# A change to a kernel

A Trainium2 kernel in raw Bass. Each change is traced through the code before it is run; then its result is given, and at the end why.

## The inputs

The reference program's inputs, by name, type and shape:

~~~text
L0_attn_x: float32 [2, 2048, 256]
L0_attn_wq: float32 [256, 256]
L0_attn_bq: float32 [256]
L0_attn_wu: float32 [256, 256]
L0_attn_bu: float32 [256]
L0_ffn_ln_gamma: float32 [256]
L0_ffn_ln_beta: float32 [256]
L0_ffn_fc1_q: int32 [256, 1024]
L0_ffn_fc1_scales: float32 [2, 1024]
L0_ffn_fc1_bias: float32 [1024]
L0_ffn_fc2_q: int32 [1024, 256]
L0_ffn_fc2_scales: float32 [8, 256]
L0_ffn_fc2_bias: float32 [256]
~~~

## The kernel

This version passes the check below. Parts that the changes do not touch are left out, as marked.

~~~python
import concourse.bass as bass
from concourse import mybir
from contextlib import ExitStack
COMMON_MAX_LIMIT = 60.0
def attention_times_ffn_gate(
    nc: bass.Bass,
    x: bass.AP,
    wqT: bass.AP,
    bq: bass.AP,
    wuT: bass.AP,
    bu: bass.AP,
    ln_gamma: bass.AP,
# ... lines 13 to 22 left out
):
# ... lines 24 to 28 left out
    AX = mybir.AxisListType
    P = 128
    ROWS, EMB = x.shape
    HD = 16
    CH = EMB // HD
    GROUPS = ROWS // P
    TOK = P * CH
    GPS = 4
    SETS = GROUPS // GPS
    SR = GPS * P
    EH = EMB // P
    F = fc1_q.shape[1]
    FC = F // P
    FB = EMB
    EPS = 1e-5
    SCALE = float(EMB) ** -0.5
    LN_STEPS = 30
    NB = 3
    QT = 512
    QS = TOK // QT
    VW = 32
    STACK_DMAS = 6
    GEN_DMAS = 5
# ... lines 52 to 59 left out
    with ctx:
        def sb(name, shape, dt=fp32):
            return ctx.enter_context(nc.sbuf_tensor(name, shape, dt))
        def sem(name):
            return ctx.enter_context(nc.semaphore(name))
# ... lines 65 to 67 left out
        keys = [sb("keys0", [P, TOK], f32r)]
        queries = [sb("queries0", [P, TOK], f32r)]
        with ExitStack() as ffn:
            w1_hi = ffn.enter_context(nc.sbuf_tensor("w1_hi", [P, EH, F], f32r))
            w1_lo = ffn.enter_context(nc.sbuf_tensor("w1_lo", [P, EH, F], f32r))
            hT_hi = ffn.enter_context(nc.sbuf_tensor("hT_hi", [P, EH * SR], f32r))
            hT_lo = ffn.enter_context(nc.sbuf_tensor("hT_lo", [P, EH * SR], f32r))
            y_more = ffn.enter_context(nc.sbuf_tensor("y_more", [P, 4, SR], fp32))
        keys += [sb(f"keys{b}", [P, TOK], f32r) for b in range(1, NB)]
        queries += [sb(f"queries{b}", [P, TOK], f32r) for b in range(1, NB)]
        with ExitStack() as ffn:
            y_part = ffn.enter_context(nc.sbuf_tensor("y_part", [P, SR], fp32))
            y_sum = ffn.enter_context(nc.sbuf_tensor("y_sum", [P, SR], fp32))
        values = [sb(f"values{b}", [P, CH, VW]) for b in range(NB)]
        w2 = sb("w2", [P, FC, EMB])
        wq_sb = sb("wq_sb", [P, EH, EMB])
        wu_sb = sb("wu_sb", [P, EH, EMB])
        bq_b = sb("bq_b", [P, EMB])
        bu_b = sb("bu_b", [P, EMB])
# ... lines 87 to 94 stand in the diff
        ident = sb("ident", [P, P])
        ones_row = sb("ones_row", [1, P])
        x_in = sb("x_in", [P, GPS, EMB])
        xn = sb("xn", [P, GPS, EMB])
        hn = sb("hn", [P, GPS, EMB])
        xnT = sb("xnT", [P, EH * SR])
        hT = sb("hT", [P, EH * SR])
        q_tile = sb("q_tile", [P, GPS, EMB])
        q_sq = sb("q_sq", [P, GPS * EMB])
        qT_hi = sb("qT_hi", [P, EH, GPS, P], f32r)
        qT_lo = sb("qT_lo", [P, EH, GPS, P], f32r)
        stats = sb("stats", [P, GPS, 6])
        mu = sb("mu", [P, GPS])
        ve = sb("ve", [P, GPS])
        rs = sb("rs", [P, GPS])
        nt = sb("nt", [P, GPS])
        norm2 = sb("norm2", [P, GROUPS * CH])
        shift = sb("shift", [P, GROUPS * CH])
        nmax = sb("nmax", [P, 1])
        top = sb("top", [1, 1])
        flag = sb("flag", [1, 1], i32)
        y_tiles = [y_more[:, f, :] for f in range(4)] + [ring[:, f * SR:(f + 1) * SR] for f in range(2 * FC - 4)]
        yT = [y_tiles[:FC], y_tiles[FC:]]
        st1 = q_rows[:, 0:EH * F].bitcast(i32)
        st1f = q_rows[:, EH * F:2 * EH * F]
        st2 = q_rows[:, 2 * EH * F:3 * EH * F].bitcast(i32)
        st2s = q_rows[:, 3 * EH * F:4 * EH * F]
        acc_sb = xnT[:, 0:QT]
        x_re = [x_in[:, 0, :], x_in[:, 1, :]]
        attn = [x_in[:, 2, :], x_in[:, 3, :]]
        attnT = hT[:, 0:EH * P].rearrange("p (h n) -> p h n", h=EH)
        s_sb = [xn[:, 0, :], xn[:, 1, :]]
        res = [xn[:, 2, :], xn[:, 3, :]]
        rden = hn[:, 0, 0:CH].rearrange("p (c q) -> p c q", c=CH // QS)
        neg = hn[:, 2:4, :].rearrange("p a b -> p (a b)")
        neg_hi = qT_hi[:, 0, :, :].rearrange("p a b -> p (a b)")
# ... lines 131 to 136 stand in the diff
        columns_loaded = sem("columns_loaded")
        w1_loaded = sem("w1_loaded")
        w2_loaded = sem("w2_loaded")
        wu_loaded = sem("wu_loaded")
        w1_ready = sem("w1_ready")
        w2_ready = sem("w2_ready")
        b2_halved = sem("b2_halved")
        consts_ready = sem("consts_ready")
        pool_step = sem("pool_step")
# ... lines 146 to 150 left out
        hT_in_psum = sem("hT_in_psum")
# ... lines 152 to 154 left out
        q_tile_ready = sem("q_tile_ready")
        q_rows_saved = sem("q_rows_saved")
        q_sq_ready = sem("q_sq_ready")
        norm2_ready = sem("norm2_ready")
        qT_in_psum = sem("qT_in_psum")
        qT_hi_ready = sem("qT_hi_ready")
        qT_lo_ready = sem("qT_lo_ready")
        qT_saved = sem("qT_saved")
        fc1_in_psum = sem("fc1_in_psum")
        y_part_ready = sem("y_part_ready")
        y_sum_ready = sem("y_sum_ready")
        y_ready = sem("y_ready")
# ... lines 167 to 172 stand in the diff
        fc2_in_psum = sem("fc2_in_psum")
        z_added = sem("z_added")
        gate_ready = sem("gate_ready")
        shift_step = sem("shift_step")
        shift_pe = sem("shift_pe")
        flag_ready = sem("flag_ready")
        shift_ready = sem("shift_ready")
        neg_ready = sem("neg_ready")
        shift_saved = sem("shift_saved")
        gen_loaded = sem("gen_loaded")
        gen_scored = sem("gen_scored")
        gen_reduced = sem("gen_reduced")
# ... lines 185 to 201 left out
        def after(eng, s, count):
            if not isinstance(count, int) or count > 0:
                eng.wait_ge(s, count)
# ... lines 205 to 218 left out
        def _(sp):
# ... lines 220 to 222 left out
            def save_qT(s):
                sp.wait_ge(qT_hi_ready, s + 1)
                for h in range(EH):
                    sp.dma_start(qT_w[s, h, 0], qT_hi[:, h, :, :].bitcast(fp32)).then_inc(qT_saved, 16)
                sp.wait_ge(qT_lo_ready, s + 1)
                for h in range(EH):
                    sp.dma_start(qT_w[s, h, 1], qT_lo[:, h, :, :].bitcast(fp32)).then_inc(qT_saved, 16)
            def load_stack(g, b, s_done):
                sp.dma_start(keys[b][0:32, :].bitcast(fp32).rearrange("p (h n) -> p h n", h=EH), qT_r[g]).then_inc(s_done, 16)
                sp.dma_start(keys[b][32:64, :].bitcast(fp32).rearrange("p (h n) -> p h n", h=EH), qT_r[g]).then_inc(s_done, 16)
                sp.dma_start(queries[b][0:32, :].bitcast(fp32).rearrange("p (h n) -> p h n", h=EH), qT_r[g]).then_inc(s_done, 16)
                sp.dma_start(queries[b][32:48, :].bitcast(fp32).rearrange("p (h n) -> p h n", h=EH), qT_r[g, 16:32]).then_inc(s_done, 16)
                sp.dma_start(queries[b][48:64, :].bitcast(fp32).rearrange("p (h n) -> p h n", h=EH), qT_r[g, 0:16]).then_inc(s_done, 16)
            def first_phase(s, odd, first, last):
                if not last:
# ... lines 238 to 247 stand in the diff
            sp.dma_start(bu_b[:, :], bu[None, :].to_broadcast([P, EMB])).then_inc(wu_loaded, 16)
            sp.dma_start(wu_sb[:, :, :], wuT.rearrange("(k p) n -> p k n", p=P)).then_inc(wu_loaded, 16)
            all_sets(sp, first_phase)
            sp.wait_ge(qT_saved, SETS * 2 * EH * 16)
            sp.wait_ge(consts_ready, 1)
            sp.wait_ge(flag_ready, 1)
            wide = sp.value_load(flag[0:1, 0:1])
            with sp.If(wide):
                load_stack(0, 0, gen_loaded)
                with sp.Fori(1, GROUPS) as g:
                    sp.wait_ge(gen_scored, g * (2 * CH))
                    load_stack(g, 0, gen_loaded)
                sp.wait_ge(gen_scored, GROUPS * 2 * CH)
# ... lines 261 to 264 left out
            sp.wait_ge(neg_ready, 2)
            sp.dma_start(sh_w[0], neg_hi.bitcast(fp32).rearrange("p (b r) -> p b r", b=4)).then_inc(shift_saved, 16)
            sp.dma_start(sh_w[1], neg_lo.bitcast(fp32).rearrange("p (b r) -> p b r", b=4)).then_inc(shift_saved, 16)
            sp.wait_ge(shift_saved, 32)
            for g in range(NB):
                sp.dma_start(queries[g][64:66, :].bitcast(fp32), sh_r[g]).then_inc(stack_loaded[g], 16)
            sp.wait_ge(xn_ready, SETS)
            def attention(g, u, first, last):
                sp.dma_start(x_re[u % 2], x_grp[g]).then_inc(x_reloaded[u % 2], 16)
                if not last:
                    sp.wait_ge(scored, (g + 1) * (2 * CH))
                    load_stack(g + NB, u % NB, stack_loaded[u % NB])
                    sp.dma_start(queries[u % NB][64:66, :].bitcast(fp32), sh_r[g + NB]).then_inc(stack_loaded[u % NB], 16)
# ... lines 278 to 288 left out
            sp.wait_ge(res_ready, GROUPS)
            sp.dma_start(out_grp[GROUPS - 1], res[(GROUPS - 1) % 2]).then_inc(stored[(GROUPS - 1) % 2], 16)
            for b in range(2):
                sp.wait_ge(stored[b], 16 * GROUPS // 2)
        @block.gpsimd
        def _(pool):
            pool.dma_start(b1_c[:, :], fc1_bias).then_inc(columns_loaded, 16)
            pool.dma_start(s1_c[:, :, :], fc1_scales).then_inc(columns_loaded, 16)
            pool.dma_start(gamma_c[:, :], ln_gamma).then_inc(columns_loaded, 16)
            pool.dma_start(beta_c[:, :], ln_beta).then_inc(columns_loaded, 16)
            pool.memset(ident[:, :], 0.0).then_inc(pool_step, 1)
            pool.wait_ge(pool_step, 1)
            pool.affine_select(out=ident[:, :], in_=ident[:, :], compare_op=ALU.not_equal, fill=1.0,
                               base=0, pattern=[[-1, P]], channel_multiplier=1).then_inc(pool_step, 1)
            pool.memset(ones_row[:, :], 1.0).then_inc(pool_step, 1)
            def seed_gate(s):
                after(pool, xn_ready, s + 1)
                pool.tensor_tensor(gate[:, bass.ds(s * (GPS * EMB), GPS * EMB)].rearrange("p (g e) -> p g e", g=GPS),
                                   xn[:, :, :], b2_b[:, :].unsqueeze(1).to_broadcast([P, GPS, EMB]),
                                   ALU.add).then_inc(gate_seeded, 1)
            def first_phase(s, odd, first, last):
                after(pool, q_tile_ready, s + 1)
                after(pool, norm2_ready, s)
                pool.tensor_tensor(q_sq[:, :], q_tile[:, :, :].rearrange("p g e -> p (g e)"),
                                   q_tile[:, :, :].rearrange("p g e -> p (g e)"), ALU.mult).then_inc(q_sq_ready, 1)
                if first:
                    pool.wait_ge(w1_ready, 1)
                    pool.wait_ge(w2_ready, 1)
                pool.tensor_copy(q_rows[:, bass.ds(s * (GPS * EMB), GPS * EMB)],
# ... lines 318 to 325 stand in the diff
            pool.wait_ge(pool_step, 4)
            pool.memset(keys[0][64:66, :].bitcast(fp32), 1.0).then_inc(consts_ready, 1)
            pool.wait_ge(consts_ready, 1)
            all_sets(pool, first_phase)
            def build_values(g, b):
                after(pool, pv_done, (g - (NB - 1)) * CH)
                pool.tensor_copy(values[b][:, :, 0:HD].rearrange("p (h c) d -> p h c d", h=EH),
                                 q_rows[:, bass.ds(g * EMB, EMB)].rearrange("p (h d c) -> p h c d", h=EH, d=HD))\
                    .then_inc(values_ready, 1)
            def finish(g, b, n):
                pool.wait_ge(s_ready, n)
                after(pool, stored[b], (g - b) * 8)
                pool.tensor_tensor(res[b], s_sb[b], gate[:, bass.ds(g * EMB, EMB)], ALU.mult).then_inc(gated, 1)
                pool.wait_ge(gated, n + 1)
                pool.wait_ge(x_reloaded[b], (g - b) * 8 + 16)
                pool.tensor_tensor(res[b], res[b], x_re[b], ALU.add).then_inc(res_ready, 1)
            pool.wait_ge(y_ready, SETS * FC)
            pool.wait_ge(fc2_in_psum, SETS - 1)
            pool.wait_ge(q_rows_saved, SETS)
            pool.wait_ge(gate_seeded, SETS)
            for b in range(1, NB):
                pool.memset(keys[b][:, :].bitcast(fp32), 0.0)
                last = pool.memset(queries[b][:, :].bitcast(fp32), 0.0)
            for b in range(NB):
                last = pool.memset(values[b][:, :, :], 0.0)
            last.then_inc(late_consts, 1)
            pool.wait_ge(late_consts, 1)
            for b in range(NB):
                last = pool.memset(values[b][:, :, HD:HD + 1], 1.0)
            last.then_inc(pool_step, 1)
            pool.wait_ge(pool_step, 5)
            for b in range(1, NB):
                last = pool.memset(keys[b][64:66, :].bitcast(fp32), 1.0)
            last.then_inc(late_consts, 1)
            pool.wait_ge(late_consts, 2)
            pool.wait_ge(hn_ready, SETS)
            pool.wait_ge(q_rows_saved, SETS)
            build_values(0, 0)
            build_values(1, 1)
            pool.wait_ge(gate_ready, SETS)
# ... lines 366 to 379 left out
            finish(GROUPS - 1, (GROUPS - 1) % 2, GROUPS)
        @block.scalar
        def _(act):
            def turn_xn(s):
                act.wait_ge(xnT_in_psum, s + 1)
                act.activation(xnT[:, :], PA[:, :], ACT.Copy).then_inc(xnT_ready, 1)
            def round_h(s):
                act.wait_ge(hT_ready, s + 1)
                after(act, fc1_in_psum, s * FC)
                act.activation(hT_hi[:, :], hT[:, :], ACT.Copy).then_inc(hT_hi_ready, 1)
            def silu_gate(s):
                act.wait_ge(z_added, s + 1)
                part = gate[:, bass.ds(s * (GPS * EMB), GPS * EMB)]
                act.activation(part, part, ACT.Silu).then_inc(gate_ready, 1)
# ... lines 394 to 400 stand in the diff
                        after(act, fc2_in_psum, s - 1 if isinstance(s, int) else 0)
                    act.activation(yT[odd][f], y_sum[:, :], ACT.Silu).then_inc(y_ready, 1)
                    if f == 0:
                        act.wait_ge(qT_in_psum, s + 1)
                        after(act, qT_saved, s * (2 * EH * 16))
                        act.activation(qT_hi[:, :, :, :].rearrange("p h g r -> p (h g r)"), PB[:, :], ACT.Copy)\
                            .then_inc(qT_hi_ready, 1)
                    if f == 5 and not last:
                        turn_xn(s + 1)
                if not last:
# ... lines 411 to 418 stand in the diff
            silu_gate(SETS - 1)
            def attention(g, u, first, last):
                for c in range(CH):
                    for h in range(2):
                        half = (u * CH + c) * 2 + h
                        act.wait_ge(scored, g * (2 * CH) + (2 * c + h + 1))
                        if h == 0:
                            after(act, pv_done, g * CH + (c - (NB - 1)))
                        at = ((u * CH + c) % NB) * QS * QT + h * 2 * QT
                        act.activation(ring[:, at:at + 2 * QT], score_ps[half % NB][:, :], ACT.Exp,
                                       scale=SCALE).then_inc(exped, 1)
            act.wait_ge(fc2_in_psum, SETS)
            all_groups(act, attention)
        @block.vector
        def _(dve):
            def layer_norm(s):
                step = [0]
                def link(ins):
                    step[0] += 1
                    ins.then_inc(ln_step, 1)
                    dve.wait_ge(ln_step, s * LN_STEPS + step[0])
                dve.wait_ge(x_loaded, s * 16 + 16)
                for n, (src, dst, done) in enumerate(((x_in, xn, xn_ready), (xn, hn, hn_ready))):
                    for g in range(GPS):
                        last = dve.bn_stats(stats[:, g, :], src[:, g, :])
                    link(last)
                    dve.tensor_tensor(mu[:, :], stats[:, :, 1], stats[:, :, 4], ALU.add)
                    dve.tensor_tensor(nt[:, :], stats[:, :, 1], stats[:, :, 4], ALU.subtract)
                    link(dve.tensor_tensor(ve[:, :], stats[:, :, 2], stats[:, :, 5], ALU.add))
                    dve.tensor_scalar(mu[:, :], mu[:, :], 0.5, None, ALU.mult)
                    dve.scalar_tensor_tensor(out=nt[:, :], in0=nt[:, :], scalar=0.25, in1=nt[:, :],
                                             op0=ALU.mult, op1=ALU.mult)
                    link(dve.tensor_scalar(ve[:, :], ve[:, :], 1.0 / EMB, EPS, ALU.mult, ALU.add))
                    link(dve.tensor_tensor(ve[:, :], ve[:, :], nt[:, :], ALU.add))
                    yield
                    link(dve.tensor_scalar(rs[:, :].bitcast(i32), ve[:, :].bitcast(i32), 1, None,
                                           ALU.logical_shift_right))
                    link(dve.tensor_scalar(rs[:, :].bitcast(i32), rs[:, :].bitcast(i32), -1.0, float(0x5F3759DF),
                                           ALU.mult, ALU.add))
                    for _ in range(3):
                        link(dve.scalar_tensor_tensor(out=nt[:, :], in0=rs[:, :], scalar=-0.5, in1=rs[:, :],
                                                      op0=ALU.mult, op1=ALU.mult))
# ... lines 461 to 466 stand in the diff
                        after(dve, gate_seeded, s)
                    for g in range(GPS):
                        last = dve.tensor_scalar(dst[:, g, :], src[:, g, :], mu[:, g:g + 1], rs[:, g:g + 1],
                                                 ALU.subtract, ALU.mult)
                    last.then_inc(done, 1)
                    if n == 0:
                        dve.wait_ge(xn_ready, s + 1)
                    yield
                assert step[0] == LN_STEPS
            def turn_h(s):
                dve.wait_ge(hT_in_psum, s + 1)
                for h in range(EH):
                    last = dve.tensor_scalar(hT[:, h * SR:(h + 1) * SR], PB[:, h * SR:(h + 1) * SR],
                                             gamma_c[:, h:h + 1], beta_c[:, h:h + 1], ALU.mult, ALU.add)
                last.then_inc(hT_ready, 1)
            def split_h(s):
                dve.wait_ge(hT_hi_ready, s + 1)
                dve.wait_ge(hT_ready, s + 1)
                dve.tensor_tensor(hT_lo[:, :], hT[:, :], hT_hi[:, :].bitcast(fp32), ALU.subtract)\
# ... lines 486 to 492 stand in the diff
                dve.wait_ge(gate_seeded, s + 1)
# ... lines 494 to 507 stand in the diff
                after(dve, qT_in_psum, s)
                dve.tensor_tensor(q_tile[:, :, :], PA[:, :].rearrange("p (g e) -> p g e", g=GPS),
                                  bq_b[:, :].unsqueeze(1).to_broadcast([P, GPS, EMB]), ALU.add)\
                    .then_inc(q_tile_ready, 1)
                hidden(s, 0)
                dve.wait_ge(qT_hi_ready, s + 1)
                after(dve, qT_saved, s * (2 * EH * 16))
# ... lines 515 to 597 stand in the diff
                dve.tensor_copy(acc_sb, acc_ps[b]).then_inc(acc_copied, 1)
                dve.wait_ge(acc_turned, n)
                turned = acc_ps[b].rearrange("p (c q m) -> p c q m", q=QS, m=VW)
                dve.reciprocal(rden, turned[:, :, :, HD]).then_inc(rden_ready, 1)
                dve.wait_ge(rden_ready, n)
                dve.tensor_tensor(attn[b].rearrange("p (q c d) -> p c q d", q=QS, d=HD), turned[:, :, :, 0:HD],
                                  rden.unsqueeze(3).to_broadcast([P, CH // QS, QS, HD]), ALU.mult)\
                    .then_inc(attn_ready, 1)
            def project(g, b, n):
# ... lines 607 to 610 left out
                dve.tensor_tensor(s_sb[b], acc_ps[b][:, 0:EMB], bu_b[:, :], ALU.add).then_inc(s_ready, 1)
# ... lines 612 to 616 left out
            dve.wait_ge(gate_seeded, SETS)
            all_groups(dve, attention)
            normalise(GROUPS - 1, (GROUPS - 1) % 2, GROUPS)
            project(GROUPS - 1, (GROUPS - 1) % 2, GROUPS)
        @block.tensor
        def _(pe):
            def turn_xn(s):
                pe.wait_ge(xn_ready, s + 1)
                after(pe, q_tile_ready, s)
                for h in range(EH):
                    for g in range(GPS):
                        mm = pe.transpose(PA[:, h * SR + g * P:h * SR + (g + 1) * P],
                                          xn[:, g, h * P:(h + 1) * P], ident[:, :])
# ... lines 630 to 646 stand in the diff
                g = half // 2
                for k in range(half % 2 * FC // 2, (half % 2 + 1) * FC // 2):
                    mm = pe.matmul(PD[:, g * FB:(g + 1) * FB], yT[odd][k][:, g * P:(g + 1) * P], w2[:, k, :],
                                   start=(k == 0), stop=(k == FC - 1))
                if half == 2 * GPS - 1:
                    mm.then_inc(fc2_in_psum, 1)
            def first_phase(s, odd, first, last):
                pe.wait_ge(xnT_ready, s + 1)
                for g in range(GPS):
                    for k in range(EH):
                        mm = pe.matmul(PA[:, g * FB:(g + 1) * FB], xnT[:, k * SR + g * P:k * SR + (g + 1) * P],
                                       wq_sb[:, k, :], start=(k == 0), stop=(k == EH - 1))
                mm.then_inc(q_in_psum, 1)
# ... lines 660 to 669 stand in the diff
                    ffn(s, odd, first, last, [(w1_lo, hT_lo), (w1_lo, hT_hi), (w1_hi, hT_lo), (w1_hi, hT_hi)])
                with pe.Else():
# ... lines 672 to 677 stand in the diff
                        pe.wait_ge(hT_ready, s + 1)
                        for h in range(EH):
                            for g in range(GPS):
                                mm = pe.transpose(PB[:, h * SR + g * P:h * SR + (g + 1) * P],
# ... lines 682 to 727 stand in the diff
            turn_hn(0)
# ... lines 729 to 735 stand in the diff
                for h in range(2):
                    half = (u * CH + c) * 2 + h
                    after(pe, exped, g * (2 * CH) + (2 * c + h - (NB - 1)))
                    for j in range(2):
                        q = 2 * h + j
                        mm = pe.matmul(score_ps[half % NB][:, j * QT:(j + 1) * QT], keys[u % NB][:, c * P:(c + 1) * P],
                                       queries[u % NB][:, q * QT:(q + 1) * QT], start=True, stop=True)
                    mm.then_inc(scored, 1)
            def stack_count(g, b):
                return (g - b) * (STACK_DMAS * 16 // NB) + STACK_DMAS * 16
            def weigh(g, u, c):
                if c == 0:
                    pe.wait_ge(values_ready, g + 1)
                pe.wait_ge(exped, g * (2 * CH) + (2 * c + 2))
                at = ((u * CH + c) % NB) * QS * QT
                for q in range(QS):
                    mm = pe.matmul(acc_ps[u % 2][q * VW:(q + 1) * VW, :], values[u % NB][:, c, :],
                                   ring[:, at + q * QT:at + (q + 1) * QT], start=(c == 0), stop=(c == CH - 1),
                                   skip_group_check=True)
                mm.then_inc(pv_done, 1)
            def turn_acc(b, n):
                pe.wait_ge(acc_copied, n)
                for c in range(QT // P):
                    mm = pe.transpose(acc_ps[b][:, c * P:(c + 1) * P], acc_sb[:, c * P:(c + 1) * P], ident[:, :])
                mm.then_inc(acc_turned, 1)
            def turn_attn(b, n):
                pe.wait_ge(attn_ready, n)
                for h in range(EH):
                    mm = pe.transpose(acc_ps[b][:, h * P:(h + 1) * P], attn[b][:, h * P:(h + 1) * P], ident[:, :])
                mm.then_inc(attnT_in_psum, 1)
            def project(b, n):
                pe.wait_ge(attnT_ready, n)
                for h in range(EH):
                    mm = pe.matmul(acc_ps[b][:, 0:EMB], attnT[:, h, :], wu_sb[:, h, :], start=(h == 0), stop=(h == EH - 1))
                mm.then_inc(s_in_psum, 1)
# ... lines 771 to 787 left out
            pe.wait_ge(shift_pe, 3)
            pe.wait_ge(y_sum_ready, SETS * FC)
            pe.wait_ge(z_added, SETS)
            pe.wait_ge(neg_ready, 2)
            pe.wait_ge(qT_lo_ready, SETS)
# ... lines 793 to 829 left out
~~~

## The check

Each version is built for the chip and then run in the instruction-level simulator with its race detector on. The run must end, and the outputs must be finite and agree with the reference within bounds. A version can fail by a data race, a semaphore race, a deadlock, NaN or inf, wrong values, a read of memory that it has not written, or a refusal by the build. The simulator fills memory that was never written with NaN and refuses most reads of bytes that still belong to an earlier tile.

## Change 1, to the kernel above

~~~diff
--- before.py
+++ after.py
@@ -87,8 +87,8 @@
         b2_b = sb("b2_b", [P, EMB])
         b1_c = sb("b1_c", [P, FC])
         s1_c = sb("s1_c", [P, FC, EH])
-        low_max = sb("low_max", [P, 2])
-        low_top = sb("low_top", [1, 2])
+        low_max = sb("low_max", [P, 1])
+        low_top = sb("low_top", [1, 1])
         w_flag = sb("w_flag", [1, 1], i32)
         gamma_c = sb("gamma_c", [P, EH])
         beta_c = sb("beta_c", [P, EH])
@@ -131,6 +131,7 @@
         neg_lo = qT_lo[:, 0, :, :].rearrange("p a b -> p (a b)")
         PA, PB, PC, PD = [ctx.enter_context(nc.psum_tensor(f"pair{i}", [P, 2 * QT], fp32)) for i in range(4)]
         score_ps = [PA, PB, PC]
+        fc1_ps = [PC, PB, PC, PB, PC, PB, PC, PC]
         acc_ps = [PD[:, 0:QT], PD[:, QT:2 * QT]]
         x_loaded = sem("x_loaded")
         small_loaded = sem("small_loaded")
@@ -167,6 +168,7 @@
         hT_hi_ready = sem("hT_hi_ready")
         hT_lo_ready = sem("hT_lo_ready")
         w_step = sem("w_step")
+        low_top_ready = sem("low_top_ready")
         low_in_psum = sem("low_in_psum")
         w_flag_ready = sem("w_flag_ready")
         late_consts = sem("late_consts")
@@ -238,10 +240,10 @@
                     load_x(s + 1)
                 save_qT(s)
             load_x(0)
+            sp.dma_start(st1.rearrange("p (k n) -> p k n", k=EH), fc1_q.rearrange("(k p) n -> p k n", p=P)).then_inc(w1_loaded, 16)
             sp.dma_start(bq_b[:, :], bq[None, :].to_broadcast([P, EMB])).then_inc(small_loaded, 16)
             sp.dma_start(b2_b[:, :], fc2_bias[None, :].to_broadcast([P, EMB])).then_inc(small_loaded, 16)
             sp.dma_start(wq_sb[:, :, :], wqT.rearrange("(k p) n -> p k n", p=P)).then_inc(small_loaded, 16)
-            sp.dma_start(st1.rearrange("p (k n) -> p k n", k=EH), fc1_q.rearrange("(k p) n -> p k n", p=P)).then_inc(w1_loaded, 16)
             sp.dma_start(st2.rearrange("p (k n) -> p k n", k=FC), fc2_q.rearrange("(k p) n -> p k n", p=P)).then_inc(w2_loaded, 16)
             for k in range(FC):
                 sp.dma_start(st2s[:, k * EMB:(k + 1) * EMB], fc2_scales[k:k + 1, :].to_broadcast([P, EMB])).then_inc(w2_loaded, 16)
@@ -318,8 +320,16 @@
                                  q_tile[:, :, :].rearrange("p g e -> p (g e)")).then_inc(q_rows_saved, 1)
                 if not last:
                     seed_gate(s + 1)
+            pool.wait_ge(w_step, 2)
+            pool.tensor_tensor(w1_lo[:, :, :].rearrange("p k n -> p (k n)"), st1f,
+                               w1_hi[:, :, :].rearrange("p k n -> p (k n)").bitcast(fp32), ALU.subtract)\
+                .then_inc(w1_ready, 1)
             pool.wait_ge(b2_halved, 1)
             seed_gate(0)
+            pool.wait_ge(w_step, 4)
+            pool.wait_ge(w2_loaded, 16 * (1 + FC))
+            pool.tensor_tensor(w2[:, :, :].rearrange("p k n -> p (k n)"), w2[:, :, :].rearrange("p k n -> p (k n)"),
+                               st2s, ALU.mult).then_inc(w2_ready, 1)
             pool.memset(keys[0][:, :].bitcast(fp32), 0.0)
             pool.memset(queries[0][:, :].bitcast(fp32), 0.0)
             pool.memset(nmax[:, :], 0.0).then_inc(pool_step, 1)
@@ -394,7 +404,7 @@
             def first_phase(s, odd, first, last):
                 for f in range(FC):
                     act.wait_ge(fc1_in_psum, s * FC + (f + 1))
-                    act.activation(y_part[:, :], PC[:, 0:SR], ACT.Identity, bias=b1_c[:, f:f + 1],
+                    act.activation(y_part[:, :], fc1_ps[f][:, 0:SR], ACT.Identity, bias=b1_c[:, f:f + 1],
                                    scale=s1_c[:, f, 0:1]).then_inc(y_part_ready, 1)
                     act.wait_ge(y_sum_ready, s * FC + (f + 1))
                     if f == 0 and not first:
@@ -411,8 +421,19 @@
                     round_h(s + 1)
                 if not first:
                     silu_gate(s - 1)
+            flat_hi, flat_lo = (w[:, :, :].rearrange("p k n -> p (k n)") for w in (w1_hi, w1_lo))
+            act.wait_ge(w1_loaded, 16)
+            act.activation(st1f, st1, ACT.Copy, bias=-128.0).then_inc(w_step, 1)
+            act.wait_ge(w_step, 1)
+            act.activation(flat_hi, st1f, ACT.Copy).then_inc(w_step, 1)
             turn_xn(0)
+            act.wait_ge(w1_ready, 1)
+            act.activation(w2[:, :, :].rearrange("p k n -> p (k n)"), flat_lo.bitcast(fp32), ACT.Square,
+                           accum_out=low_max[:, :]).then_inc(w_step, 1)
             round_h(0)
+            act.wait_ge(w2_loaded, 16 * (1 + FC))
+            act.wait_ge(w_step, 3)
+            act.activation(w2[:, :, :].rearrange("p k n -> p (k n)"), st2, ACT.Copy, bias=-128.0).then_inc(w_step, 1)
             act.wait_ge(small_loaded, 48)
             act.wait_ge(columns_loaded, 64)
             all_sets(act, first_phase)
@@ -461,6 +482,7 @@
                         link(dve.tensor_tensor(nt[:, :], nt[:, :], ve[:, :], ALU.mult))
                         link(dve.scalar_tensor_tensor(out=rs[:, :], in0=nt[:, :], scalar=1.5, in1=rs[:, :],
                                                       op0=ALU.add, op1=ALU.mult))
+                    yield
                     if n == 0:
                         after(dve, xnT_in_psum, s)
                         after(dve, hT_in_psum, s)
@@ -486,7 +508,7 @@
                     .then_inc(hT_lo_ready, 1)
             def hidden(s, f):
                 dve.wait_ge(y_part_ready, s * FC + (f + 1))
-                dve.scalar_tensor_tensor(out=y_sum[:, :], in0=PC[:, SR:2 * SR], scalar=s1_c[:, f, 1:2],
+                dve.scalar_tensor_tensor(out=y_sum[:, :], in0=fc1_ps[f][:, SR:2 * SR], scalar=s1_c[:, f, 1:2],
                                          in1=y_part[:, :], op0=ALU.mult, op1=ALU.add).then_inc(y_sum_ready, 1)
             def add_z(s):
                 dve.wait_ge(fc2_in_psum, s + 1)
@@ -494,14 +516,55 @@
                 part = gate[:, bass.ds(s * (GPS * EMB), GPS * EMB)]
                 dve.scalar_tensor_tensor(out=part, in0=PD[:, :], scalar=0.5, in1=part, op0=ALU.mult, op1=ALU.add)\
                     .then_inc(z_added, 1)
+            def find_shift(part):
+                if part == 0:
+                    dve.wait_ge(norm2_ready, SETS)
+                    dve.wait_ge(pool_step, 4)
+                    dve.tensor_reduce(nmax[:, :], norm2[:, :], AX.X, ALU.max).then_inc(shift_step, 1)
+                elif part == 1:
+                    dve.wait_ge(shift_pe, 1)
+                    dve.tensor_reduce(top[:, :], PA[0:1, 0:P], AX.X, ALU.max).then_inc(shift_step, 1)
+                    dve.wait_ge(shift_step, 2)
+                    dve.tensor_scalar(flag[:, :], top[:, :], COMMON_MAX_LIMIT / SCALE, None, ALU.is_gt).then_inc(flag_ready, 1)
+                elif part == 2:
+                    dve.wait_ge(shift_pe, 2)
+                    dve.tensor_copy(nmax[:, :], PA[:, QT:QT + 1]).then_inc(shift_step, 1)
+                    dve.wait_ge(shift_step, 3)
+                    dve.tensor_scalar(shift[:, :], norm2[:, :], nmax[:, 0:1], None, ALU.max).then_inc(shift_step, 1)
+                    dve.wait_ge(flag_ready, 1)
+                    wide = dve.value_load(flag[0:1, 0:1])
+                    with dve.If(wide):
+                        dve.wait_ge(norm2_ready, SETS)
+                        dve.wait_ge(shift_step, 4)
+                        dve.memset(q_sq[:, :], 0.0).then_inc(gen_reduced, 1)
+                        dve.wait_ge(gen_reduced, 1)
+                        with dve.Fori(0, GROUPS) as g:
+                            for c in range(CH):
+                                for h in range(2):
+                                    dve.wait_ge(gen_scored, g * (2 * CH) + (2 * c + h + 1))
+                                    dve.tensor_reduce(q_sq[:, bass.ds(g * (2 * CH) + (2 * c + h), 1)],
+                                                      PA[:, :], AX.X, ALU.max).then_inc(gen_reduced, 1)
+                        dve.wait_ge(gen_reduced, GROUPS * 2 * CH + 1)
+                        dve.tensor_reduce(shift[:, :], q_sq[:, :].rearrange("p (t h) -> p t h", h=2), AX.X, ALU.max)\
+                            .then_inc(shift_step, 1)
+                        dve.wait_ge(shift_step, 5)
+                    dve.wait_ge(shift_step, 4)
+                    dve.tensor_copy(nmax[:, :], shift[:, 0:1]).then_inc(shift_ready, 1)
+                else:
+                    dve.wait_ge(shift_pe, 3)
+                    dve.wait_ge(qT_saved, SETS * 2 * EH * 16)
+                    dve.tensor_scalar(neg, PA[:, 0:QT], -1.0, None, ALU.mult).then_inc(neg_ready, 1)
+                    dve.tensor_scalar(neg_hi, PA[:, 0:QT], -1.0, None, ALU.mult).then_inc(shift_ready, 1)
+                    dve.wait_ge(neg_ready, 1)
+                    dve.wait_ge(shift_ready, 2)
+                    dve.tensor_tensor(neg_lo, neg, neg_hi.bitcast(fp32), ALU.subtract).then_inc(neg_ready, 1)
             def first_phase(s, odd, first, last):
                 norm = None if last else layer_norm(s + 1)
                 if first:
                     dve.wait_ge(low_in_psum, 1)
-                    dve.tensor_reduce(low_top[:, 0:1], PC[0:1, 0:P], AX.X, ALU.max).then_inc(w_step, 1)
-                    dve.tensor_reduce(low_top[:, 1:2], PC[0:1, P:2 * P], AX.X, ALU.min).then_inc(w_step, 1)
-                    dve.wait_ge(w_step, 6)
-                    dve.tensor_tensor(w_flag[:, :], low_top[:, 0:1], low_top[:, 1:2], ALU.not_equal).then_inc(w_flag_ready, 1)
+                    dve.tensor_reduce(low_top[:, :], PC[0:1, 0:P], AX.X, ALU.max).then_inc(low_top_ready, 1)
+                    dve.wait_ge(low_top_ready, 1)
+                    dve.tensor_scalar(w_flag[:, :], low_top[:, :], 0.0, None, ALU.is_gt).then_inc(w_flag_ready, 1)
                 dve.wait_ge(q_in_psum, s + 1)
                 after(dve, q_sq_ready, s)
                 after(dve, q_rows_saved, s)
@@ -515,83 +578,35 @@
                 dve.tensor_tensor(qT_lo[:, :, :, :].rearrange("p h g r -> p (h g r)"), PB[:, :],
                                   qT_hi[:, :, :, :].rearrange("p h g r -> p (h g r)").bitcast(fp32),
                                   ALU.subtract).then_inc(qT_lo_ready, 1)
-                if first:
-                    dve.wait_ge(w2_loaded, 16 * (1 + FC))
-                    dve.scalar_tensor_tensor(out=w2[:, :, :].rearrange("p k n -> p (k n)"), in0=st2, scalar=-128.0, in1=st2s,
-                                             op0=ALU.add, op1=ALU.mult).then_inc(w2_ready, 1)
                 for f in range(1, FC):
                     hidden(s, f)
-                    if 1 <= f <= 4 and not last:
+                    if 1 <= f <= 6 and not last:
                         next(norm)
-                    if f == (1 if last else 5):
+                    if f == (2 if last else 7):
                         dve.wait_ge(q_sq_ready, s + 1)
                         dve.tensor_reduce(norm2[:, bass.ds(s * (GPS * CH), GPS * CH)].rearrange("p (t c) -> p t c", c=CH // EH),
                                           q_sq[:, :].rearrange("p (t d c) -> p t c d", d=HD, c=CH // EH), AX.X, ALU.add)\
                             .then_inc(norm2_ready, 1)
+                        if last:
+                            find_shift(0)
+                    if last and 4 <= f <= 6:
+                        find_shift(f - 3)
                 if not last:
                     for _ in norm:
-                        raise AssertionError("a fifth part")
+                        raise AssertionError("a seventh part")
                     turn_h(s + 1)
                 if not first:
                     add_z(s - 1)
                 if not last:
                     split_h(s + 1)
+            for _ in layer_norm(0):
+                pass
             dve.wait_ge(small_loaded, 48)
             dve.wait_ge(columns_loaded, 64)
             dve.tensor_scalar(b2_b[:, :], b2_b[:, :], 0.5, None, ALU.mult).then_inc(b2_halved, 1)
-            for _ in layer_norm(0):
-                pass
             turn_h(0)
             split_h(0)
-            dve.wait_ge(w1_loaded, 16)
-            dve.tensor_scalar(st1f, st1, -128.0, None, ALU.add).then_inc(w_step, 1)
-            dve.wait_ge(w_step, 1)
-            flat_hi, flat_lo = (w[:, :, :].rearrange("p k n -> p (k n)") for w in (w1_hi, w1_lo))
-            dve.tensor_copy(flat_hi, st1f).then_inc(w_step, 1)
-            dve.wait_ge(w_step, 2)
-            dve.tensor_tensor(flat_lo, st1f, flat_hi.bitcast(fp32), ALU.subtract).then_inc(w1_ready, 1)
-            dve.wait_ge(w1_ready, 1)
-            dve.tensor_reduce(low_max[:, 0:1], flat_lo.bitcast(fp32), AX.X, ALU.max).then_inc(w_step, 1)
-            dve.tensor_reduce(low_max[:, 1:2], flat_lo.bitcast(fp32), AX.X, ALU.min).then_inc(w_step, 1)
             all_sets(dve, first_phase)
-            dve.wait_ge(norm2_ready, SETS)
-            dve.wait_ge(pool_step, 4)
-            dve.tensor_reduce(nmax[:, :], norm2[:, :], AX.X, ALU.max).then_inc(shift_step, 1)
-            dve.wait_ge(shift_pe, 1)
-            dve.tensor_reduce(top[:, :], PA[0:1, 0:P], AX.X, ALU.max).then_inc(shift_step, 1)
-            dve.wait_ge(shift_step, 2)
-            dve.tensor_scalar(flag[:, :], top[:, :], COMMON_MAX_LIMIT / SCALE, None, ALU.is_gt).then_inc(flag_ready, 1)
-            dve.wait_ge(shift_pe, 2)
-            dve.tensor_copy(nmax[:, :], PA[:, QT:QT + 1]).then_inc(shift_step, 1)
-            dve.wait_ge(shift_step, 3)
-            dve.tensor_scalar(shift[:, :], norm2[:, :], nmax[:, 0:1], None, ALU.max).then_inc(shift_step, 1)
-            dve.wait_ge(flag_ready, 1)
-            wide = dve.value_load(flag[0:1, 0:1])
-            with dve.If(wide):
-                dve.wait_ge(norm2_ready, SETS)
-                dve.wait_ge(shift_step, 4)
-                dve.memset(q_sq[:, :], 0.0).then_inc(gen_reduced, 1)
-                dve.wait_ge(gen_reduced, 1)
-                with dve.Fori(0, GROUPS) as g:
-                    for c in range(CH):
-                        for h in range(2):
-                            dve.wait_ge(gen_scored, g * (2 * CH) + (2 * c + h + 1))
-                            dve.tensor_reduce(q_sq[:, bass.ds(g * (2 * CH) + (2 * c + h), 1)],
-                                              [PA, PB][h][:, :], AX.X, ALU.max).then_inc(gen_reduced, 1)
-                dve.wait_ge(gen_reduced, GROUPS * 2 * CH + 1)
-                dve.tensor_reduce(shift[:, :], q_sq[:, :].rearrange("p (t h) -> p t h", h=2), AX.X, ALU.max)\
-                    .then_inc(shift_step, 1)
-                dve.wait_ge(shift_step, 5)
-            dve.wait_ge(shift_step, 4)
-            dve.tensor_copy(nmax[:, :], shift[:, 0:1]).then_inc(shift_ready, 1)
-            dve.wait_ge(shift_pe, 3)
-            dve.wait_ge(hT_in_psum, SETS)
-            dve.wait_ge(qT_saved, SETS * 2 * EH * 16)
-            dve.tensor_scalar(neg, PA[:, 0:QT], -1.0, None, ALU.mult).then_inc(neg_ready, 1)
-            dve.tensor_scalar(neg_hi, PA[:, 0:QT], -1.0, None, ALU.mult).then_inc(shift_ready, 1)
-            dve.wait_ge(neg_ready, 1)
-            dve.wait_ge(shift_ready, 2)
-            dve.tensor_tensor(neg_lo, neg, neg_hi.bitcast(fp32), ALU.subtract).then_inc(neg_ready, 1)
             add_z(SETS - 1)
             def normalise(g, b, n):
                 dve.wait_ge(pv_done, n * CH)
@@ -630,17 +645,21 @@
                 mm.then_inc(xnT_in_psum, 1)
             def turn_hn(s):
                 pe.wait_ge(hn_ready, s + 1)
-                after(pe, qT_lo_ready, s)
+                after(pe, y_sum_ready, s * FC - 2)
                 for h in range(EH):
                     for g in range(GPS):
                         mm = pe.transpose(PB[:, h * SR + g * P:h * SR + (g + 1) * P],
                                           hn[:, g, h * P:(h + 1) * P], ident[:, :])
                 mm.then_inc(hT_in_psum, 1)
             def fc1(s, f, pieces):
-                after(pe, y_sum_ready, s * FC + f)
+                before = max([n for n in range(f) if fc1_ps[n] is fc1_ps[f]], default=-1)
+                if before >= 0 or f == 0:
+                    after(pe, y_sum_ready, s * FC + before + 1)
+                else:
+                    pe.wait_ge(qT_lo_ready, s + 1)
                 for k in range(EH):
                     for n, (w, h) in enumerate(pieces):
-                        mm = pe.matmul(PC[:, k * QT:(k + 1) * QT], w[:, k, f * P:(f + 1) * P],
+                        mm = pe.matmul(fc1_ps[f][:, k * QT:(k + 1) * QT], w[:, k, f * P:(f + 1) * P],
                                        h[:, k * SR:(k + 1) * SR], start=(n == 0), stop=(n == len(pieces) - 1))
                 mm.then_inc(fc1_in_psum, 1)
             def fc2(odd, half):
@@ -660,10 +679,8 @@
                 pe.wait_ge(hT_lo_ready, s + 1)
                 pe.wait_ge(hT_hi_ready, s + 1)
                 if first:
-                    pe.wait_ge(w_step, 4)
-                    for n in range(2):
-                        mm = pe.transpose(PC[0:1, n * P:(n + 1) * P], low_max[:, n:n + 1], ident[:, :])
-                    mm.then_inc(low_in_psum, 1)
+                    pe.wait_ge(w_step, 3)
+                    pe.transpose(PC[0:1, 0:P], low_max[:, :], ident[:, :]).then_inc(low_in_psum, 1)
                     pe.wait_ge(w_flag_ready, 1)
                     wide_w.append(pe.value_load(w_flag[0:1, 0:1]))
                 with pe.If(wide_w[0]):
@@ -672,6 +689,8 @@
                     ffn(s, odd, first, last, [(w1_hi, hT_lo), (w1_hi, hT_hi)])
             def ffn(s, odd, first, last, pieces):
                 for f in range(FC):
+                    if last and 4 <= f <= 6:
+                        find_shift(f - 4)
                     fc1(s, f, pieces)
                     if f == 0:
                         pe.wait_ge(q_tile_ready, s + 1)
@@ -682,46 +701,43 @@
                                                   q_tile[:, g, h * P:(h + 1) * P], ident[:, :])
                         mm.then_inc(qT_in_psum, 1)
                         after(pe, y_ready, s * FC)
+                        if not first:
+                            pe.wait_ge(w2_ready, 1)
+                    if not last and f == 7:
+                        turn_hn(s + 1)
                     if not first:
                         fc2(1 - odd, f)
                     if not last and f == 5:
                         turn_xn(s + 1)
-                    if not last and f == 6:
-                        turn_hn(s + 1)
-            def make_shift():
-                pe.wait_ge(y_ready, SETS * FC)
-                pe.wait_ge(w2_ready, 1)
-                pe.wait_ge(z_added, SETS - 1)
-                fc2(1, 0)
-                pe.wait_ge(shift_step, 1)
-                pe.wait_ge(q_tile_ready, SETS)
-                pe.transpose(PA[0:1, 0:P], nmax[:, 0:1], ident[:, :]).then_inc(shift_pe, 1)
-                fc2(1, 1)
-                pe.wait_ge(shift_step, 2)
-                pe.matmul(PA[:, QT:QT + 1], ones_row[0:1, :], top[0:1, 0:1], start=True, stop=True).then_inc(shift_pe, 1)
-                fc2(1, 2)
-                pe.wait_ge(flag_ready, 1)
-                wide = pe.value_load(flag[0:1, 0:1])
-                with pe.If(wide):
-                    pe.wait_ge(qT_lo_ready, SETS)
-                    pe.wait_ge(shift_step, 4)
-                    with pe.Fori(0, GROUPS) as g:
-                        pe.wait_ge(gen_loaded, g * (GEN_DMAS * 16) + GEN_DMAS * 16)
-                        for c in range(CH):
-                            for h in range(2):
-                                pe.wait_ge(gen_reduced, g * (2 * CH) + (2 * c + h + 1))
-                                for j in range(2):
-                                    mm = pe.matmul([PA, PB][h][:, j * QT:(j + 1) * QT], keys[0][:, c * P:(c + 1) * P],
-                                                   queries[0][:, (2 * h + j) * QT:(2 * h + j + 1) * QT],
-                                                   start=True, stop=True)
-                                mm.then_inc(gen_scored, 1)
-                fc2(1, 3)
-                pe.wait_ge(shift_ready, 1)
-                for b in range(4):
-                    mm = pe.transpose(PA[:, b * P:(b + 1) * P], shift[:, b * P:(b + 1) * P], ident[:, :])
-                mm.then_inc(shift_pe, 1)
-                for half in range(4, 2 * GPS):
-                    fc2(1, half)
+            def find_shift(part):
+                if part == 0:
+                    pe.wait_ge(shift_step, 1)
+                    pe.wait_ge(q_tile_ready, SETS)
+                    pe.transpose(PA[0:1, 0:P], nmax[:, 0:1], ident[:, :]).then_inc(shift_pe, 1)
+                elif part == 1:
+                    pe.wait_ge(shift_step, 2)
+                    pe.matmul(PA[:, QT:QT + 1], ones_row[0:1, :], top[0:1, 0:1], start=True, stop=True)\
+                        .then_inc(shift_pe, 1)
+                else:
+                    pe.wait_ge(flag_ready, 1)
+                    wide = pe.value_load(flag[0:1, 0:1])
+                    with pe.If(wide):
+                        pe.wait_ge(qT_lo_ready, SETS)
+                        pe.wait_ge(shift_step, 4)
+                        with pe.Fori(0, GROUPS) as g:
+                            pe.wait_ge(gen_loaded, g * (GEN_DMAS * 16) + GEN_DMAS * 16)
+                            for c in range(CH):
+                                for h in range(2):
+                                    pe.wait_ge(gen_reduced, g * (2 * CH) + (2 * c + h + 1))
+                                    for j in range(2):
+                                        mm = pe.matmul(PA[:, j * QT:(j + 1) * QT], keys[0][:, c * P:(c + 1) * P],
+                                                       queries[0][:, (2 * h + j) * QT:(2 * h + j + 1) * QT],
+                                                       start=True, stop=True)
+                                    mm.then_inc(gen_scored, 1)
+                    pe.wait_ge(shift_ready, 1)
+                    for b in range(4):
+                        mm = pe.transpose(PA[:, b * P:(b + 1) * P], shift[:, b * P:(b + 1) * P], ident[:, :])
+                    mm.then_inc(shift_pe, 1)
             wide_w = []
             pe.wait_ge(pool_step, 3)
             turn_xn(0)
@@ -729,7 +745,10 @@
             pe.wait_ge(small_loaded, 48)
             pe.wait_ge(columns_loaded, 64)
             all_sets(pe, first_phase)
-            make_shift()
+            pe.wait_ge(y_ready, SETS * FC)
+            pe.wait_ge(z_added, SETS - 1)
+            for half in range(2 * GPS):
+                fc2(1, half)
             def scores(g, u, c):
                 if c == 0:
                     pe.wait_ge(stack_loaded[u % NB], stack_count(g, u % NB))
~~~

### Trace

1. The hunks, in order.
 - `low_max` and `low_top` shrink to one column.
 - New `fc1_ps` alternates PC and PB, except that f=7 takes PC again. New semaphore `low_top_ready`.
 - SP issues the `st1` load earlier.
 - Pool prologue gains the `w1_lo` subtract and the `w2` multiply.
 - ACT reads `fc1_ps[f]`; its prologue gains two Copies for w1, a Square with `accum_out`, and a Copy into `w2`.
 - `layer_norm` gains a yield. `hidden` reads `fc1_ps[f]`.
 - DVE's shift search becomes `find_shift(0..3)` inside the last set, and its w1/w2 preparation goes.
 - PE: `turn_hn` moves to f=7 with a new wait, `fc1` has new waits, `find_shift` replaces `make_shift`, and the last fc2 runs plainly.

2. Weight preparation, who writes before whom. ACT waits `w1_loaded` 16, writes `st1f` (`w_step` 1), waits 1, writes `w1_hi` (2). Pool waits `w_step` 2 and writes `w1_lo` (`w1_ready` 1). ACT waits that, squares `w1_lo` into `w2` as scratch with sums in `low_max` (3). It waits 3 before `w2 = st2 - 128` (4). Pool waits 4 and `w2_loaded` 16*(1+FC), then multiplies by `st2s` (`w2_ready` 1). Only ACT now increments `w_step`, so each value has one meaning. The scratch size matches: EH*F = EH*FC*128 = FC*EMB. PSUM is absent from both Pool operations.

3. Does Pool overwrite the staging inside `q_rows` too early? Its first save waits `w1_ready` and `w2_ready`, and Pool has passed `w_step` 4, which follows the ACT reads of `st1`, `st1f` and `st2`. Its own read of `st2s` is covered by `w2_ready`. Ordered.

4. Could the prologues wait in a circle? Pool makes `ident` and `ones_row` (`pool_step` 3) before its waits. PE then turns xn and hn, needing only DVE's `layer_norm(0)`, which needs x. ACT's `turn_xn(0)` follows; `w1_ready` needs only `w_step` 2. `round_h(0)` needs `hT_ready`, for which DVE needs hn, `small_loaded`, `columns_loaded` and its own halving. Pool's `seed_gate(0)` needs `b2_halved` and `xn_ready`, neither behind Pool. ACT then reaches `w_step` 4 and frees Pool. No cycle.

5. The flag. PE waits `w_step` 3 before transposing `low_max` into PC row 0. DVE waits `low_in_psum`, reduces, waits `low_top_ready`, writes `w_flag`. PE waits `w_flag_ready` before `fc1(0)` writes PC. A sum of squares above zero marks any nonzero remainder, the question that max != min asked apart from a constant nonzero remainder, which is now caught as well. Subtracting 128 from the integer codes is harmless in fp32.

6. Layer norm parts. Each of two passes yields three times, so six. DVE calls `next` at f=1..6; the closing loop resumes after the sixth yield, reaches the assertion on 30 links, and ends without raising. xn is done at f=3, hn at f=6. PE's `turn_xn(s+1)` at f=5 waits for xn, which needs hidden(3) at most. `turn_hn(s+1)` at f=7 comes after `fc1(7)`, and hn needs hidden(6), fed by `fc1(6)`. Both can be met.

7. PSUM pairs in fc1, with FC=8 as the list implies. f=0 on PC waits `y_sum_ready` s*8, the whole prior set. f=1 on PB has no earlier user in the set and waits `qT_lo_ready` s+1; DVE waited `qT_hi_ready` before that subtract, so both readers of the qT pair are finished. f=2 has before=0 and waits s*8+1. f=3 has before=1 and waits s*8+2. f=6 has before=4, and f=7 has before=6, waiting s*8+7. `y_sum` follows `y_part`, so the ACT read of the half-pair is covered as well.

8. Does `turn_hn` collide with fc1 data in PB? For set s+1 it waits (s+1)*8-2 = s*8+6, which means hidden(0..5) are done; f=5 is the last PB user. For set 0 the count is -2 and `after` skips it, with PB unused so far. The next qT transposes into PB wait `hT_ready`, which is incremented after `turn_h` has read PB. Closed.

9. The old `turn_hn` wait on `qT_lo_ready` is gone. Within the same set, `fc1(1)` waits that semaphore on PE before f=7. So the removed order remains.

10. Shift search, last set. DVE at f=2 writes norm2, then part 0 reduces to `nmax` (`shift_step` 1). PE before `fc1(4)` waits 1 and transposes into PA (`shift_pe` 1); PA's q was read, by `q_tile_ready` SETS. DVE after hidden(4) makes `top` (2) and the flag. PE before `fc1(5)` waits 2 and broadcasts (`shift_pe` 2); `fc1(4)` was already issued, so hidden(4) can run. DVE after hidden(5) copies `nmax` (3), makes `shift` (4) and reaches `shift_ready` 1. PE before `fc1(6)` waits it and transposes to PA (`shift_pe` 3). DVE after hidden(6) writes neg. Each PE wait depends on an fc1 issued before it.

11. Wide branch with PA alone. The DVE memset makes `gen_reduced` 1. Score i waits i+1, hence all i previous reductions, before PE writes PA again. DVE's reduction i waits `gen_scored` i+1. The first: 1 and 1; the last leaves `gen_reduced` GROUPS*2*CH+1, which DVE waits. SP's loader needs only `qT_saved`, `consts_ready` and `flag_ready`, and for each later group `gen_scored`; its set work is already issued, and `consts_ready` is from Pool's prologue.

12. Removed `hT_in_psum` wait before neg, which lies in hn. DVE waits `hT_in_psum` SETS in `turn_h(SETS-1)` at the end of the previous set, ahead in its own stream. That transpose is the last hn reader. The `qT_saved` wait before `neg_hi` and `neg_lo` is retained.

13. fc2. `w2_ready` is waited in each set that is not first, before any fc2. PD: `add_z(s-2)` precedes DVE's `q_tile` of set s, which PE waits before `fc2(…, 0)`. The final fc2 waits `z_added` SETS-1 and `y_ready` SETS*FC. Then `fc2_in_psum` reaches SETS and `add_z(SETS-1)` follows. Closed.

14. Later reuse. Attention takes PA, PB and PC after PE waits `neg_ready` 2, `y_sum_ready` SETS*FC and `qT_lo_ready` SETS. Pool clears the keys over `w1_lo` after `y_ready` SETS*FC, which follows all fc1 reads and, on ACT, the Square.

15. Weighing. No fault was found. The riskiest new access is `turn_hn` writing PB after fc1 used it, closed by `after(pe, y_sum_ready, s * FC - 2)`; next is neg over hn, closed in `turn_h`. What remains uncertain is builder acceptance of nested branches in PE and of Pool writing the f32r `w1_lo`; the Trainium skill does not say. The forecast is a pass.

Verdict before the run: it passes the check (chance of passing: 82 in 100).

### Result

The version passed the check.

## Why change 1 passed

A near version failed with a semaphore race:

~~~text
SemaphoreRace: DVE (I-2396) increments semaphore 134:w_step from 4 to 5 and is not ordered after Pool (I-493)'s wait for it >= 4, which can be met by Activation (I-816) (incremented it to 4) and also by this update: on hardware the wait may pass after either.
~~~

From that version to this one:

~~~diff
--- before.py
+++ after.py
@@ -169,4 +169,5 @@
         hT_lo_ready = sem("hT_lo_ready")
         w_step = sem("w_step")
+        low_top_ready = sem("low_top_ready")
         low_in_psum = sem("low_in_psum")
         w_flag_ready = sem("w_flag_ready")
@@ -562,6 +563,6 @@
                 if first:
                     dve.wait_ge(low_in_psum, 1)
-                    dve.tensor_reduce(low_top[:, :], PC[0:1, 0:P], AX.X, ALU.max).then_inc(w_step, 1)
-                    dve.wait_ge(w_step, 5)
+                    dve.tensor_reduce(low_top[:, :], PC[0:1, 0:P], AX.X, ALU.max).then_inc(low_top_ready, 1)
+                    dve.wait_ge(low_top_ready, 1)
                     dve.tensor_scalar(w_flag[:, :], low_top[:, :], 0.0, None, ALU.is_gt).then_inc(w_flag_ready, 1)
                 dve.wait_ge(q_in_psum, s + 1)
~~~

The change moves weight preparation onto ACT and Pool. Pool's multiply starts on `pool.wait_ge(w_step, 4)`, where 4 must mean that ACT's `act.activation(w2[:, :, :]..., st2, ACT.Copy, bias=-128.0).then_inc(w_step, 1)` has finished. This holds only if no other engine's increment of `w_step` can supply that 4.

The near version had DVE raise it too, from `dve.tensor_reduce(low_top[:, :], PC[0:1, 0:P], ...)`. That reduce follows `low_in_psum`, which PE gives after `pe.wait_ge(w_step, 3)`; nothing orders it after ACT's fourth increment, which also waits for `w2_loaded`. DVE could therefore supply the 4, and Pool could multiply `w2` while it holds the Square's scratch output or a half-written copy. The message says this: DVE's update is not ordered after Pool's wait for `>= 4`, which either ACT's or DVE's increment can meet. The run happened to see DVE go from 4 to 5.

In this version the reduce increments `low_top_ready`, and DVE waits for that before `w_flag`. `w_step` counts ACT's four steps alone. The rule is that an increment which a `>=` wait does not count, but which could meet it in place of one that it counts, must be ordered after that wait or after the increments that it counts.

On a chip. No chip run of this version is shown, and a pass in the simulator leaves that open.

The trace in hindsight. The forecast was right. Step 2 decided it: "Only ACT now increments `w_step`, so each value has one meaning", and step 5 follows the `low_top_ready` handshake that makes this true. Recounted: six yields, 30 links, `turn_hn` at (s+1)*8-2 = s*8+6, and the last `gen_reduced` value GROUPS*2*CH+1 all agree with the code. Step 15 named `turn_hn` into PB as the riskiest access; its wait does close that one, while the near failure lay in the semaphore of step 2. The pass settles the two builder doubts of step 15, nested branches on PE and Pool writing `w1_lo`, for the build and simulator only. Step 7 inferred FC=8 from the list.

To carry over. When preparation steps are moved to another engine and counted on one semaphore, list every engine that still increments it, and check that no other engine's increment can supply a value that a wait means for one particular step.
